# A change to a kernel

A Trainium2 kernel in raw Bass. Each change is traced through the code before it is run; then its result is given, and at the end why.

## The inputs

From the reference program:

~~~python
kernel_name = 'mk_early_fusion_d1_tok_img256_r4_9b449a'
~~~

The reference program's inputs, by name, type and shape:

~~~text
x: float32 [128, 64, 64, 1]
txt: float32 [128, 32, 64]
L0_tok_p_w: float32 [3, 32]
L0_tok_p_b: float32 [32]
L0_tok_fw1: float32 [4, 32, 32, 12, 12, 2]
L0_tok_fw2: float32 [4, 32, 32, 12, 12, 2]
L0_tok_w_w: float32 [4, 32, 32]
L0_tok_w_b: float32 [4, 32]
L0_tok_bn_g: float32 [4, 32]
L0_tok_bn_b: float32 [4, 32]
L0_tok_q_w: float32 [32, 1]
L0_tok_q_b: float32 [1]
L0_attn_E: float32 [64, 256]
L0_attn_Dx: float32 [256, 64]
L0_attn_Dy: float32 [256, 64]
L0_ffn_Wr: float32 [64, 8]
L0_ffn_W1s: float32 [64, 256]
L0_ffn_b1s: float32 [256]
L0_ffn_W2s: float32 [256, 64]
L0_ffn_b2s: float32 [64]
L0_ffn_W1p: float32 [8, 64, 256]
L0_ffn_b1p: float32 [8, 256]
L0_ffn_W2p: float32 [8, 256, 64]
L0_ffn_b2p: float32 [8, 64]
~~~

## The kernel

This version passes the check below. Parts that the changes do not touch are left out, as marked.

~~~python
from contextlib import ExitStack
import numpy as np
import concourse.bass as bass
from concourse import mybir
F32 = mybir.dt.float32
ALU = mybir.AluOpType
ACT = mybir.ActivationFunctionType
AX = mybir.AxisListType
P = 128
S = 64
C = 32
G = P // C
PX = S * S
M1 = M2 = 12
KX = 2 * M1
MODES = M1 * M2
HALF = MODES // 2
CH = 512
NCH = PX // CH
NB = 18
# ... lines 21 to 23 left out
ACC = DCZ + 2
def shape_constants():
# ... lines 26 to 43 left out
    turned = [6 * j + 2 * h + e for j in range(2) for e in range(2) for h in range(3)]
# ... lines 45 to 47 left out
    for g in range(G):
        for s in range(2):
            for a2 in range(2):
                for r in range(4):
                    for b in range(4):
                        p, x = 32 * g + 16 * a2 + 4 * r + b, 16 * r + 4 * (2 * s + a2) + b
                        c, sn = np.cos(ang * x * kx), np.sin(ang * x * kx)
                        for k in range(2):
                            cols, part = slice(16 * k, 16 * k + M1), slice(M1 * k, M1 * k + M1)
                            im = slice(32 + 16 * k, 32 + 16 * k + M1)
# ... lines 58 to 103 left out
def at_least(eng, sem, value):
    if isinstance(value, int) and value <= 0:
        return
    eng.wait_ge(sem, value)
def walk(eng, n, body, head=2):
# ... lines 109 to 123 left out
class Semaphores:
    def __init__(self, ctx, nc):
        def sem(name):
            return ctx.enter_context(nc.semaphore(name))
# ... lines 128 to 145 left out
        self.sp_ready = sem("sp_ready")
        self.sp_out0 = sem("sp_out0")
        self.sp_out1 = sem("sp_out1")
        self.w_in = sem("w_in")
        self.w_tmp = sem("w_tmp")
        self.w_fix = sem("w_fix")
        self.mix_done = sem("mix_done")
        self.mix_low = sem("mix_low")
        self.mix_high = sem("mix_high")
# ... lines 155 to 159 left out
        self.t_ready = sem("t_ready")
        self.um_done = sem("um_done")
        self.uo_ready = sem("uo_ready")
# ... lines 163 to 168 left out
        self.aggr = sem("aggr")
# ... lines 170 to 180 left out
        self.ev_v = sem("ev_v")
# ... lines 182 to 185 left out
        self.wall_in = sem("wall_in")
        self.gw_done = sem("gw_done")
        self.gw_ready = sem("gw_ready")
# ... lines 189 to 195 left out
        self.lx_ready_v = sem("lx_ready_v")
# ... lines 197 to 201 left out
        self.mixw_in = sem("mixw_in")
        self.ms_done = sem("ms_done")
        self.sx_done = sem("sx_done")
# ... lines 205 to 212 left out
        self.lx_ready = sem("lx_ready")
# ... lines 214 to 221 left out
class Chain:
    def __init__(self, eng, sem, base=0):
        self.eng, self.sem, self.base, self.n = eng, sem, base, 0
    def then(self, ins):
        self.n += 1
        ins.then_inc(self.sem, 1)
        self.eng.wait_ge(self.sem, self.base + self.n)
def transform_y(nc, K, ps, vt):
    for t in range(2):
        for a in range(4):
            for g in range(G):
                rows = slice(C * a, C * a + C)
# ... lines 234 to 236 left out
def transform_x(nc, K, ps, at):
    for s in range(2):
        for t in range(2):
            for j in range(2):
                for g in range(G):
                    rows = slice(C * g, C * g + C)
# ... lines 243 to 246 left out
def turn_pixels(nc, vt, px, half, pair):
    def cols(t):
        return t[:, 2 * pair:2 * pair + 2, CH * half:CH * half + CH]
    return nc.vector.transpose(cols(vt), cols(px.rearrange("p (g m) -> p g m", g=G)))
def turn_rows(nc, at, ps, s):
    return nc.vector.transpose(at[:, s], ps[:, 2 * s:2 * s + 2].rearrange("p a (x c) -> p c a x", c=C))
# ... lines 253 to 275 stand in the diff
        for r in range(2):
            for q in range(4):
                k, h = q // 2, q % 2
                rows, at = slice(C * q, C * q + C), 64 * k + C * turn
                src = raw[rows, CH * n:CH * n + CH].rearrange("p (m r) -> p r m", r=2)[:, r if turn == 0 else 1 - r]
                ins = nc.tensor.matmul(ps[at:at + C, h, CH // 2 * r:CH // 2 * r + CH // 2], signed[rows, turn * (1 - r), :], src,
                                       start=True, stop=True)
    return ins
def image_phase(nc, sems, K, images, isp, fw, par, d):
    s = sems
    B = K["images"]
    with ExitStack() as ctx:
        def sb(name, shape):
            return ctx.enter_context(nc.sbuf_tensor("im_" + name, shape, F32))
        px, vt, at, sx = sb("u", [P, PX]), sb("vt", [P, G, 1024]), sb("at", [P, 2, C, 32]), sb("sx", [P, 6, B])
        raw, ct, signed = sb("raw", [P, C * MODES]), sb("ct", [P, 2, HALF]), sb("signed", [P, 2, C])
        lift, rows_x, mid, dc = sb("lift", [4, P]), sb("rows", [P, 4]), sb("mid", [P, 2]), sb("dc", [1, B])
        ps = ctx.enter_context(nc.psum_tensor("im_ps", [P, 2, 4, CH], F32))
        gram, wflat, view = K["gram"], K["mixw"][:, :, :].rearrange("p m r -> p (m r)"), spectra(K)
        block = ctx.enter_context(nc.Block())
        def load_image(eng, a, g):
            img = images.rearrange("(g c) (r a b) y -> a c g r (b y)", g=G, r=4, a=4)
            eng.dma_start(px[C * a:C * a + C, 1024 * g:1024 * g + 1024].rearrange("p (r m) -> p r m", r=4), img[a][:, g])\
                .then_inc((s.u_in0, s.u_in1)[g // 2], 16)
        def load_raw(eng, k, h):
            q = 2 * k + h
            src = fw[k][0].rearrange("i o x y r -> i (o x y r)")[:, C * MODES * h:C * MODES * h + C * MODES]
            eng.dma_start(raw[C * q:C * q + C, :], src).then_inc(s.w_in, 16)
        def store_spectrum(eng, j, done):
            for k in range(2):
                for ri in range(2):
                    at = 64 * j + C * ri + 16 * k
                    eng.dma_start(isp[k, ri].rearrange("(e h x b) -> h x e b", e=6, h=2, x=M1)[j], sx[at:at + M1]).then_inc(done, 16)
        def place_spectrum(eng, part, done):
            cols = slice(HALF * B // 2 * part, HALF * B // 2 * part + HALF * B // 2)
            eng.dma_start(K["xm"][0:P:C, cols], isp.rearrange("k r m -> (k r) m")[:, cols]).then_inc(done, 16)
# ... lines 312 to 317 left out
        def _(eng):
# ... lines 319 to 329 left out
            eng.wait_ge(s.sp_ready, 1)
# ... lines 331 to 345 left out
        def _(act):
# ... lines 347 to 361 left out
            nc.scalar.copy(K["lift_st"][:, :], lifted).then_inc(s.wq_ready, 1)
            nc.scalar.copy(signed[:, 0, 0:4], lifted).then_inc(s.wq_ready, 1)
            nc.scalar.activation(signed[:, 1, 0:4], lifted, ACT.Copy, scale=-1.0).then_inc(s.wq_ready, 1)
            for q in range(4):
                rows = slice(C * q, C * q + C)
                nc.scalar.copy(K["lift_px"][rows, C * q:C * q + 4], lifted[rows]).then_inc(s.wq_ready, 1)
            act.wait_ge(s.u_in0, 128)
            act.wait_ge(s.u_in1, 128)
            nc.scalar.activation(K["mixw"][:, 0:PX // 2, :].rearrange("p m r -> p (m r)"), px[:, :], ACT.Square, accum_out=gram[:, 0:1]).then_inc(s.act_step, 1)
            act.wait_ge(s.act_step, 1)
            for n in range(FOLDS):
                if n == 0:
                    act.wait_ge(s.sp_ready, 1)
                    store_spectrum(act, 1, s.sp_out1)
                act.wait_ge(s.pw_done, n + 1)
                nc.scalar.copy(*fold_out(n, 0)).then_inc(s.pw_ready, 1)
        @block.vector
        def _(dve):
# ... lines 380 to 383 left out
            ve.memset(K["one"][:, :], 1.0).then_inc(s.aggr, 1)
            ve.memset(gram[:, 3:4], 0.0).then_inc(s.aggr, 1)
            ve.memset(K["xm"][:, 2 * HALF * B:], 0.0).then_inc(s.aggr, 1)
# ... lines 387 to 397 left out
            ve.tensor_copy(sx[:, :, :].rearrange("p e (g c) -> p e g c", g=G),
                           ps[:, 1, :, 0:6 * C].rearrange("p g (c e) -> p e g c", e=6)).then_inc(s.sp_ready, 1)
# ... lines 400 to 406 left out
            dve.wait_ge(s.aggr, 3)
            dve.wait_ge(s.sp_ready, 1)
# ... lines 409 to 420 left out
        def _(pe):
# ... lines 422 to 431 left out
            pe.wait_ge(s.w_in, 64)
            pe.wait_ge(s.act_step, 1)
            for n in range(FOLDS):
                if n == 1:
                    pe.wait_ge(s.sp_ready, 1)
# ... lines 437 to 447 left out
    B = K["images"]
# ... lines 449 to 458 left out
def mix_parameters(eng, s, K, par, layer):
    for g in range(G):
        rows = slice(C * g, C * g + C)
        for name in ("w_b", "bn_g", "bn_b"):
            eng.dma_start(K[name][rows, :], par[name][layer].rearrange("(c o) -> c o", o=1)).then_inc(s.par_in, 16)
def channel_weights(eng, s, K, par, layer, slot, done):
    for g in range(G):
        rows = slice(C * g, C * g + C)
        eng.dma_start(K["wbd"][rows, slot, rows], par["w_w"][layer]).then_inc(done, 16)
def dense_weights(eng, s, K, par, layer):
    for q in range(4):
        src = par["w_w"][layer].rearrange("c (o d) -> c o d", o=1).broadcast_to([C, G, C])
        eng.dma_start(K["wall"][C * q:C * q + C, :].rearrange("p (o d) -> p o d", o=G), src).then_inc(s.wall_in, 16)
def mix_scalar(nc, act, s, K, M, first):
    act.wait_ge(s.s_ready, 1)
    acc, junk, yb = K["acc"], M["junk"], M["yb"]
    for n in range(NB):
        nb = n % 2
        act.wait_ge(s.mix_done, n + 1)
        nc.scalar.copy(unit(K, n, 0), yb[:, nb, 0]).then_inc(s.ev_a, 1)
# ... lines 479 to 482 left out
        nc.scalar.activation(junk[:, 0, lo:CH], yb[:, nb, 0, lo:CH], ACT.Square,
                             accum_out=acc[:, Y2 + 2 * n:Y2 + 2 * n + 1]).then_inc(s.ms_done, 1)
        if n == 0:
            nc.scalar.activation(junk[64:P, 0, 0:P], yb[64:P, 0, 0, 0:P], ACT.Square,
                                 accum_out=acc[64:P, Y2 + 2 * NB:Y2 + 2 * NB + 1]).then_inc(s.st_done, 1)
        at_least(act, s.ms_done, 2 * n)
        act.wait_ge(s.ev_v, n + 1)
        nc.scalar.activation(junk[:, 1, :], unit(K, n, 1), ACT.Square,
                             accum_out=acc[:, Y2 + 2 * n + 1:Y2 + 2 * n + 2]).then_inc(s.ms_done, 1)
def mix_vector(nc, dve, s, K, M, first):
    ve = nc.vector
# ... lines 494 to 502 stand in the diff
                                       1.0, 0.0, ALU.mult, ALU.add, acc[rows, at:at + 1])
    for n in range(NB):
        nb = n % 2
        dve.wait_ge(s.mix_done, n + 1)
        ve.tensor_copy(unit(K, n, 1), yb[:, nb, 1]).then_inc(s.ev_v, 1)
# ... lines 508 to 511 left out
        product(n, 0, slice(P if n == 0 else 0, CH), slice(0, P), YZ + 2 * n).then_inc(s.zt_done, 1)
        if n == 0:
            product(n, 0, slice(0, P), slice(64, P), YZ + 2 * NB).then_inc(s.step, 1)
            ve.tensor_copy(zc[:, :], zb[0:C, 0, 0, 0:P]).then_inc(s.step, 1)
            dve.wait_ge(s.step, 2)
            ve.tensor_tensor_reduce(dc[:, :], zc[:, :], zc[:, :], 1.0, 0.0, ALU.mult, ALU.add,
                                    acc[0:C, DCZ + first:DCZ + first + 1]).then_inc(s.step, 1)
            dve.wait_ge(s.step, 3)
            ve.tensor_tensor(dc[:, :], zc[:, :], unit(K, 0, 0)[0:C, 0:P], ALU.add).then_inc(s.step, 1)
        dve.wait_ge(s.ev_v, n + 1)
# ... lines 522 to 524 left out
        product(n, 1, slice(0, CH), slice(0, P), YZ + 2 * n + 1).then_inc(s.zt_done, 1)
        if n == 4:
            dve.wait_ge(s.zt_done, 10)
            for x in range(1, M1):
                at = B * ((x - 1) % 4)
                if x > 4:
                    dve.wait_ge(s.step, x)
                ve.tensor_tensor_reduce(junk[0:64, 3, at:at + B], view[0:64, 0, 0, x], view[0:64, 0, 1, M1 - x], 1.0, 0.0,
# ... lines 533 to 547 stand in the diff
        for j in range(2):
            for r in range(2):
                for k in range(2):
                    rows = slice(64 * k + C * r, 64 * k + C * r + C)
                    at = 64 * j + C * r
                    ins = nc.tensor.matmul(zb[at:at + C, nb, k, :], zw[rows, rows], unit(K, n, j)[rows], start=True, stop=True)
# ... lines 554 to 558 left out
        for x4 in range(4):
            x = 4 * xq + x4
            for j in range(2):
                for r in range(2):
                    for k in range(2):
                        rows = slice(64 * k, 64 * k + 64)
                        at = 64 * j + C * r
# ... lines 566 to 572 stand in the diff
    c = Chain(dve, s.n_step)
    c.then(ve.tensor_tensor(w[:, :], K["acc"][:, :], K["wtab"][:, :], ALU.mult))
    c.then(ve.tensor_reduce(t[:, 0:1], w[:, :], AX.X, ALU.add))
    c.then(ve.bn_stats(st[:, 0:6], K["dc"][:, :]))
    c.then(ve.bn_aggr(st[:, 6:8], st[:, 0:6]))
    if first:
        gram, pst = K["gram"], K["pst"]
        c.then(ve.memset(ones[:, :], 1.0))
# ... lines 581 to 586 stand in the diff
    if first:
        c.then(ve.tensor_tensor(t[:, 9:10], pst[:, 0:1], t[:, 5:6], ALU.mult))
        for q in range(2):
            c.then(ve.tensor_tensor(t[:, 10:11], pst[:, 1 + q:2 + q], t[:, 6 + q:7 + q], ALU.mult))
            c.then(ve.scalar_tensor_tensor(out=t[:, 9:10], in0=t[:, 10:11], scalar=2.0, in1=t[:, 9:10],
                                           op0=ALU.mult, op1=ALU.add))
        c.then(ve.tensor_tensor(t[:, 9:10], t[:, 9:10], pst[:, 0:1], ALU.mult))
        c.then(ve.tensor_tensor(t[:, 2:3], t[:, 2:3], t[:, 9:10], ALU.add))
        for q in range(2):
            c.then(ve.tensor_tensor(t[:, 10:11], pst[:, 1 + q:2 + q], pst[:, 1 + q:2 + q], ALU.mult))
            c.then(ve.tensor_scalar(t[:, 10:11], t[:, 10:11], float(B), None, ALU.mult))
            c.then(ve.tensor_tensor(t[:, 10:11], t[:, 10:11], K["grid_sq"][:, 0:1], ALU.mult))
            c.then(ve.tensor_tensor(t[:, 2:3], t[:, 2:3], t[:, 10:11], ALU.add))
    c.then(ve.tensor_scalar(t[:, 8:9], t[:, 2:3], inv, EPS, ALU.mult, ALU.add))
    c.then(ve.tensor_scalar(t[:, 9:10], t[:, 4:5], 1.0 / PX / PX, None, ALU.mult))
    c.then(ve.tensor_tensor(t[:, 8:9], t[:, 8:9], t[:, 9:10], ALU.add))
    dve.sem_inc(s.aggr, 1)
    dve.wait_ge(s.act_step, 1)
    c.then(ve.reciprocal(t[:, 12:13], t[:, 11:12]))
    c.then(ve.tensor_tensor(scale, t[:, 12:13], K["bn_g"][:, 0:1], ALU.mult))
    c.then(ve.scalar_tensor_tensor(out=t[:, 13:14], in0=t[:, 3:4], scalar=1.0 / PX, in1=K["w_b"][:, 0:1],
                                   op0=ALU.mult, op1=ALU.add))
    c.then(ve.tensor_tensor(t[:, 13:14], K["w_b"][:, 0:1], t[:, 13:14], ALU.subtract))
    c.then(ve.tensor_tensor(t[:, 13:14], t[:, 13:14], scale, ALU.mult))
    c.then(ve.tensor_tensor(bias, K["bn_b"][:, 0:1], t[:, 13:14], ALU.add))
    dve.sem_inc(s.aggr, 1)
def norm_tensor(nc, pe, s, K, first, t, st, ones, ps):
    pe.wait_ge(s.aggr, 1)
    if first:
        nc.tensor.matmul(ps[:, 3:6], ones[:, :], K["gram"][:, 0:3], start=True, stop=True)
    else:
        pe.wait_ge(s.gw_ready, 1)
        nc.tensor.matmul(ps[:, 0:1], K["gw"][:, :], K["one"][:, :], start=True, stop=False)
    nc.tensor.matmul(ps[:, 0:1], K["groupsum"][:, :], t[:, 0:1], start=first, stop=True)
    nc.tensor.matmul(ps[:, 1:3], K["groupsum"][0:C, :], st[:, 6:8], start=True, stop=True).then_inc(s.pe_step, 1)
# ... lines 622 to 644 left out
        block = vt[:, k // 32, C * (k % 32):C * (k % 32) + C]
        ins = nc.tensor.matmul(ps[C * (k % 4):C * (k % 4) + C, :], block, block, start=(k < 4), stop=(k >= P - 4))
    return ins
def modes_window(K, i):
    B = K["images"]
    flat = K["xm"][:, G * i:G * i + 1]
    return bass.AP(flat.tensor, flat.offset, [list(flat.ap[0]), [KX * B, 6], [1, G], [B, 32]])
def turn_spectrum(nc, K, yt, i):
    return nc.vector.transpose(yt[:, :, :, :], modes_window(K, i))
def layer_phase(nc, sems, tag, K, V, n, images, par, fw, layer, scale_bias):
    s = sems
    first = images is not None
    scale, bias = scale_bias
    with ExitStack() as ctx:
        v = ctx.enter_context(nc.sbuf_tensor(f"p_v{tag}", [P, 3, PX], F32))
        vt = ctx.enter_context(nc.sbuf_tensor(f"p_vt{tag}", [P, G, 1024], F32))
        at = ctx.enter_context(nc.sbuf_tensor(f"p_at{tag}", [P, 2, C, 32], F32))
        sp = ctx.enter_context(nc.sbuf_tensor(f"p_sp{tag}", [P, G, 6, 32], F32))
        st = ctx.enter_context(nc.sbuf_tensor(f"p_t{tag}", [P, 2, 16, C, 2], F32))
        yt = ctx.enter_context(nc.sbuf_tensor(f"p_yt{tag}", [P, 6, G, C], F32))
        ps = ctx.enter_context(nc.psum_tensor(f"p_ps{tag}", [P, 2, 4, CH], F32))
        n_w = ctx.enter_context(nc.sbuf_tensor(f"n_w{tag}", [P, ACC], F32))
# ... lines 667 to 672 stand in the diff
        M = mix_buffers(K, ps, vt[:, :, :].rearrange("p g m -> p (g m)"))
        def store_half(eng, i, half):
            b = i % 2
            for a in range(4):
# ... lines 677 to 682 stand in the diff
            def load(i, half):
                at_least(eng, s.um_done, 2 * i - 1 + half if i else 0)
                if first:
                    img = images.rearrange("(n g) (r a b) y -> n g a r (b y)", g=G, r=4, a=4)[i]
# ... lines 687 to 691 left out
            if first:
                mix_parameters(eng, s, K, par, layer)
                for half in range(2):
                    for g in range(G):
# ... lines 696 to 699 left out
            else:
                dense_weights(eng, s, K, par, layer)
                for half in range(2):
                    load(0, half)
                mix_parameters(eng, s, K, par, layer)
                channel_weights(eng, s, K, par, layer, 0, s.w_in)
            eng.wait_ge(s.zed_done, NB)
# ... lines 707 to 723 stand in the diff
                        nc.gpsimd.tensor_copy(view[64 * k:64 * k + 64, :, j, :, G * i:G * i + G],
# ... lines 725 to 735 stand in the diff
                field = v[:, 1 + i % 2].rearrange("p (g m) -> p g m", g=G)
                if i >= 2:
                    act.wait_ge(u_out[2 * (i % 2) + half], 64 * (i // 2))
                    act.wait_ge(s.vt_ready, 4 * (i - 2) + 2 * half + 2)
                act.wait_ge(s.um_done, 2 * i + half + 1)
                for q in range(2):
                    nc.scalar.activation(field[:, 2 * q:2 * q + 2, CH * half:CH * half + CH], ps[:, e, 2 * q:2 * q + 2, :], ACT.Relu,
                                         bias=bias, scale=scale).then_inc(s.uo_ready, 1)
            mix_scalar(nc, act, s, K, M, first)
            act.wait_ge(s.aggr, 2)
            nc.scalar.activation(n_t[:, 11:12], n_t[:, 8:9], ACT.Sqrt).then_inc(s.act_step, 1)
            act.wait_ge(s.aggr, 3)
# ... lines 748 to 756 stand in the diff
            def spectrum_turn(i):
                at_least(dve, s.ix_done, 2 * i)
                turn_spectrum(nc, K, yt, i).then_inc(s.yt_ready, 1)
            def inverse_turn(i):
                for half in range(2):
                    dve.wait_ge(s.ix_done, 2 * i + half + 1)
                    if i >= 1:
                        dve.wait_ge(s.um_done, 2 * (i - 1) + half + 1)
                    turn_inverse(nc, st, ps[:, 1], half).then_inc(s.t_ready, 1)
# ... lines 766 to 770 left out
            def pixels_turn(i, half, pair):
                at_least(dve, s.fy_done, i)
                at_least(dve, s.gm_done, i)
                dve.wait_ge(s.uo_ready, 4 * i + 2 * half + pair + 1)
                turn_pixels(nc, vt, v[:, 1 + i % 2], half, pair).then_inc(s.vt_ready, 1)
            def modes_turn(i):
                dve.wait_ge(s.fx_done, i + 1)
                at_least(dve, s.sx_done, 4 * i)
                turn_modes(nc, sp, ps[:, 0]).then_inc(s.sp_ready, 1)
            def gram_sum(i):
                moments, total = ps[:, 1, 0, 0:C], K["gacc"][:, :]
                dve.wait_ge(s.gm_done, i + 1)
                dve.wait_ge(s.gm_ready, i + 1)
                ve.tensor_tensor(total, total, moments, ALU.add).then_inc(s.gm_ready, 1)
            mix_vector(nc, dve, s, K, M, first)
# ... lines 786 to 807 stand in the diff
                    pixels_turn(i, 0, 1)
                    pixels_turn(i, 1, 0)
                    pixels_turn(i, 1, 1)
# ... lines 811 to 815 left out
        def _(pe):
            depth, weights = (4, K["pwbd"][:, :]) if first else (C, K["wbd"][:, 0, :])
            def pixels(i, half):
                e = half
                pe.wait_ge(u_in[half], 16 * loads * i + 16 * (loads + before))
                if half == 0:
                    at_least(pe, s.sp_ready, i)
                else:
                    pe.wait_ge(s.t_ready, 2 * i + 2)
                    at_least(pe, s.gm_ready, i)
                pe.nop(nofuse=True)
                for a in range(4):
                    for g in range(G):
                        rows, col = slice(C * g, C * g + depth), CH * (4 * half + a)
                        nc.tensor.matmul(ps[C * a:C * a + C, e, g, :], weights[rows, C * g:C * g + C], v[rows, 0, col:col + CH],
                                         start=True, stop=False, skip_group_check=True)
                if half == 0:
                    pe.wait_ge(s.t_ready, 2 * i + 1)
                    pe.nop(nofuse=True)
                inverse_y(nc, K, ps[:, e], st, half).then_inc(s.um_done, 1)
            def spectrum(i):
                pe.wait_ge(s.yt_ready, i + 1)
                if not (isinstance(i, int) and i == 0):
                    pe.wait_ge(s.gm_ready, i)
                    pe.wait_ge(s.uo_ready, 4 * i)
# ... lines 841 to 843 left out
            def y_product(i, more):
                pe.wait_ge(s.vt_ready, 4 * i + 4)
                if more:
                    pe.wait_ge(s.uo_ready, 4 * i + 6)
                else:
                    pe.wait_ge(s.sp_ready, i + 1)
                pe.nop(nofuse=True)
                transform_y(nc, K, ps[:, 0], vt).then_inc(s.fy_done, 1)
            def moments(i, more):
                if more:
                    pe.wait_ge(s.uo_ready, 4 * i + 7)
                else:
                    pe.wait_ge(s.gm_ready, i + 1)
                pe.nop(nofuse=True)
                gram_product(nc, ps[:, 1, 0, 0:C], vt).then_inc(s.gm_done, 1)
            def x_product(i):
# ... lines 860 to 868 stand in the diff
            pe.wait_ge(s.zt_done, 2 * NB)
            spectrum(0)
# ... lines 871 to 886 stand in the diff
    NV = 9
    scale, bias = scale_bias
    with ExitStack() as ctx:
        def sb(name, shape):
            return ctx.enter_context(nc.sbuf_tensor("l_" + name, shape, F32))
        n_w, n_t, n_s, n_1 = sb("nw", [P, ACC]), sb("nt", [P, 16]), sb("ns", [C, 8]), sb("n1", [P, 1])
        w_sp, qs = sb("wsp", [P, C]), sb("qs", [P, 4])
        own, scratch = sb("v", [P, 4, PX]), sb("j", [P, 4 * CH + P])
        ps = ctx.enter_context(nc.psum_tensor("l_ps", [P, 8, CH], F32))
        M = mix_buffers(K, ps[:, :, :].rearrange("p (e b) c -> p e b c", e=2), scratch)
        spare = K["mixw"][:, :, :].rearrange("p m r -> p (m r)")
        pj = spare[:, PX:PX + 9 * CH]
        sj, tx = pj[:, 0:6 * B], pj[:, 6 * B:18 * B]
        xf = K["xm"]
# ... lines 901 to 909 left out
        block = ctx.enter_context(nc.Block())
        @block.gpsimd
        def _(pool):
            nc.gpsimd.memset(L["ones"][:, :], 1.0).then_inc(s.yo_zero, 1)
        @block.sync
        def _(eng):
# ... lines 916 to 926 left out
            with nc.allow_non_contiguous_dma("the last channel weights, turned"):
                for g in range(G):
                    eng.dma_start(L["wt"][:, g, :], d["w_w"][layer].rearrange("c o -> o c")).then_inc(s.const_in, 16)
# ... lines 930 to 943 left out
        def _(act):
            mix_scalar(nc, act, s, K, M, False)
            act.wait_ge(s.aggr, 2)
            nc.scalar.activation(n_t[:, 11:12], n_t[:, 8:9], ACT.Sqrt).then_inc(s.act_step, 1)
            for k in range(0, 9, 2):
                act.wait_ge(s.pj_done, k + 1)
                nc.scalar.copy(lines(k), ps[:, k % 7, :].rearrange("p (x b) -> p x b", b=B)).then_inc(s.pj_ready, 1)
            act.wait_ge(s.pj_ready, 5)
            act.wait_ge(s.pj_ready_v, 4)
            for t in range(4):
                cols = slice(3 * B * (t % 2), 3 * B * (t % 2) + 3 * B)
                act.dma_start(project[t // 2][:, :, cols], pj[C * t:C * t + 4, :].rearrange("p (x m) -> p x m", x=M1)).then_inc(s.pj_out, 16)
            act.wait_ge(s.pj_out, 64)
            src = project.rearrange("k (j r) x m -> k j r x m", j=2)
            for j in range(2):
                for r in range(2):
                    for k in range(2):
                        at = 64 * j + KX * r + M1 * k
                        act.dma_start(sj[at:at + M1, :], src[k, j, r]).then_inc(s.pj_in, 16)
            for half in range(2):
                act.wait_ge(s.lx_done, half + 1)
                nc.scalar.copy(tx[:, 3 * B * half:3 * B * half + 3 * B], ps[:, half, 0:3 * B]).then_inc(s.lx_ready, 1)
            act.wait_ge(s.lx_ready, 2)
            act.wait_ge(s.lx_ready_v, 2)
            act.dma_start(spread, tx).then_inc(s.lx_out, 16)
            act.wait_ge(s.lx_out, 16)
            src = spread.rearrange("(t a x) (k m) -> a t k x m", t=2, a=4, k=M2)
            for a in range(4):
                for t in range(2):
                    at = 32 * a + M2 * t
                    act.dma_start(sy[at:at + M2, :].rearrange("p (x m) -> p x m", x=16), src[a, t]).then_inc(s.lx_in, 16)
            for k in range(0, 8, 2):
                act.wait_ge(s.sum_done, k + 1)
                nc.scalar.activation(hb[:, CH * k:CH * k + CH], ps[:, k, :], ACT.Identity, bias=qs[:, 3:4]).then_inc(s.hq_ready, 1)
        @block.vector
# ... lines 979 to 984 stand in the diff
            norm_vector(nc, dve, s, K, B, False, scale_bias, n_w, n_t, n_s, n_1, ps[:, 0, :])
            dve.wait_ge(s.const_in, 16 * 13)
            ve.tensor_tensor(qs[:, 0:1], scale, L["q4"][:, :], ALU.mult).then_inc(s.wq_ready, 1)
# ... lines 988 to 999 left out
            for half in range(2):
                dve.wait_ge(s.lx_done, half + 1)
                ve.tensor_copy(tx[:, 3 * B * (2 + half):3 * B * (3 + half)], ps[:, 2 + half, 0:3 * B]).then_inc(s.lx_ready_v, 1)
# ... lines 1003 to 1007 left out
        def _(pe):
# ... lines 1009 to 1014 left out
            nc.tensor.matmul(ps[:, 7, 1:2], L["ones"][:, :], qs[0:C, 1:2], start=True, stop=True).then_inc(s.wq_done, 1)
# ... lines 1016 to 1048 left out
            def spectra_rows():
                pe.wait_ge(s.lx_in, 128)
                pe.nop(nofuse=True)
                for r in range(4):
                    for b in range(4):
                        for a in range(4):
                            rows, at = slice(32 * a, 32 * a + 2 * M2), B * (4 * r + b)
# ... lines 1056 to 1058 left out
            pe.wait_ge(s.lx_ready, 2)
            pe.wait_ge(s.lx_ready_v, 2)
# ... lines 1061 to 1067 left out
def operator(nc, ctx, sems, d, h_img):
    B = d["x"].shape[0]
    n = B // G
    layers = d["w_w"].shape[0]
# ... lines 1072 to 1078 stand in the diff
        "gacc": sb("gacc", [P, C]), "wall": sb("wall", [P, P]), "gw": sb("gw", [C, P]), "one": sb("one", [C, 1]),
    }
    names = ("dfty", "dftx", "idftx", "idfty", "groupsum", "wtab", "grid_sq")
    for name in names:
        K[name] = sb(name, list(d[name].shape))
    K["grid_px"] = d["grid_px"]
    sb_t = sb("scale_bias", [P, 2])
    scale_bias = (sb_t[:, 0:1], sb_t[:, 1:2])
    V = nc.dram_tensor("field", (n, P, PX), F32).ap()
    isp = nc.dram_tensor("image_spectrum", (2, 2, 2 * HALF * B), F32).ap()
    project = nc.dram_tensor("projected_spectrum", (2, 4, M1, 6 * B), F32).ap()
    spread = nc.dram_tensor("projected_rows", (P, 12 * B), F32).ap()
    par = {"w_w": d["w_w"], "w_b": d["w_b"], "bn_g": d["bn_g"], "bn_b": d["bn_b"]}
    images = d["x"].rearrange("b x y o -> b x (y o)")
    s = sems
    fw = (d["fw1"], d["fw2"])
    for name, shape in (("lift_px", [P, P]), ("lift_st", [P, 4])):
        K[name] = sb(name, shape)
    image_phase(nc, s, K, images, isp, fw, par, d)
    end_phase(nc, s)
    layer_phase(nc, s, "_0", K, V, n, images, par, fw, 0, scale_bias)
# ... lines 1100 to 1115 left out
    ve = nc.vector
# ... lines 1117 to 1121 left out
    chain.then(ve.scalar_tensor_tensor(out=w[:, 1], in0=w[:, 1], scalar=0.25, in1=w[:, 1], op0=ALU.mult, op1=ALU.mult))
# ... lines 1123 to 1126 left out
def token_norm_phase(nc, sems, W, h_img, txt, d, le_dram):
    s = sems
    h = W["e"]
    T, B, D = h.shape
    halves = (slice(0, B // 2), slice(B // 2, B))
    with ExitStack() as ctx:
        le = ctx.enter_context(nc.sbuf_tensor("t_le", [T, B, D], F32))
        w = ctx.enter_context(nc.sbuf_tensor("t_w", [T, 6, B], F32))
        raw = ctx.enter_context(nc.sbuf_tensor("t_raw", [P, 2, 2, D], F32))
        rawy = ctx.enter_context(nc.sbuf_tensor("t_rawy", [P, 2, D], F32))
        rawe = ctx.enter_context(nc.sbuf_tensor("t_rawe", [D, 2, P], F32))
        ps = ctx.enter_context(nc.psum_tensor("t_ps", [P, 6, P], F32))
        block = ctx.enter_context(nc.Block())
        @block.sync
        def _(eng):
            for half, done in zip(halves, (s.in_a, s.in_b)):
                eng.dma_start(h[0:S, half], h_img.rearrange("n g (t d) -> t (n g) d", d=D)[:, half]).then_inc(done, 16)
                eng.dma_start(h[S:T, half], txt.rearrange("b t d -> t b d")[:, half]).then_inc(done, 16)
            for side in range(2):
                eng.dma_start(raw[:, :, side], d["Dx"].rearrange("(q p) d -> p q d", p=P)).then_inc(s.w_in, 16)
            eng.dma_start(rawy[:, :, :], d["Dy"].rearrange("(q p) d -> p q d", p=P)).then_inc(s.w_in, 16)
            eng.dma_start(rawe[:, :, :], d["E"].rearrange("d (q n) -> d q n", q=2)).then_inc(s.w_in, 16)
            eng.dma_start(W["decay"][:, :], d["decay"]).then_inc(s.const_in, 16)
            eng.wait_ge(s.const_in, 16)
            for g, half in enumerate(halves):
                eng.wait_ge(s.aggr, 7 + g)
# ... lines 1153 to 1155 left out
        def _(pe):
            pe.wait_ge(s.w_in, 64)
# ... lines 1158 to 1165 left out
        def _(act):
            for g, half in enumerate(halves):
                act.wait_ge(s.aggr, 1 + g)
                nc.scalar.activation(le[:, half], h[:, half], ACT.Square).then_inc(s.act_step, 1)
            for g, half in enumerate(halves):
                act.wait_ge(s.aggr, 3 + g)
                nc.scalar.activation(w[:, 4, half], w[:, 3, half], ACT.Sqrt).then_inc(s.act_step, 1)
            for g, half in enumerate(halves):
                act.wait_ge(s.aggr, 5 + g)
                nc.scalar.activation(w[:, 5, half], w[:, 2, half], ACT.Sqrt).then_inc(s.act_step, 1)
        @block.vector
        def _(dve):
# ... lines 1178 to 1184 left out
            for half, done in zip(halves, (s.in_a, s.in_b)):
                dve.wait_ge(done, 32)
# ... lines 1187 to 1189 left out
                dve.sem_inc(s.aggr, 1)
            for g, half in enumerate(halves):
# ... lines 1192 to 1194 left out
                dve.sem_inc(s.aggr, 1)
            for g, half in enumerate(halves):
# ... lines 1197 to 1203 left out
                dve.sem_inc(s.aggr, 1)
                c.then(ve.tensor_tensor(h[:, half], h[:, half], spread_over(w1, D), ALU.mult))
            for g, half in enumerate(halves):
# ... lines 1207 to 1209 left out
                dve.sem_inc(s.aggr, 1)
def expert_weights(nc, eng, X, d, done):
    D = d["Wr"].shape[0]
    E = X["w1"].shape[1] - 1
    for half in range(2):
        rows = slice(D * half, D * half + D)
        eng.dma_start(X["w1"][rows, 0, :], d["W1s"]).then_inc(done, 16)
        eng.dma_start(X["w1"][rows, 1:, :], d["W1p"].rearrange("e d f -> d e f")).then_inc(done, 16)
        eng.dma_start(X["units"][rows, :], d["eye"][0:D, 0:D]).then_inc(done, 16)
    eng.dma_start(X["w2"][:, 0], d["W2s"].rearrange("(t p) d -> p t d", p=P)).then_inc(done, 16)
# ... lines 1220 to 1225 left out
def update_phase(nc, sems, W, X, d, usum):
    s = sems
    T, B, D = W["e"].shape
    n, CT = B // 8, 4 * T
    with ExitStack() as ctx:
# ... lines 1231 to 1235 left out
        block = ctx.enter_context(nc.Block())
# ... lines 1237 to 1241 left out
        def _(pe):
            def turned(i):
# ... lines 1244 to 1269 left out
                        ins = nc.tensor.matmul(image_pairs(pr[at:at + 32, i // 2 % 2, 0:CT]), W["ones"][:, :], tokens_of(i, h, q),
                                               start=(q == 0), stop=(q == 1))
# ... lines 1272 to 1319 left out
    B, T = usum.shape
# ... lines 1321 to 1325 left out
        block = ctx.enter_context(nc.Block())
# ... lines 1327 to 1360 left out
def attention_phase(nc, sems, W, h_img, txt, coef, le_dram, e2t_dram):
    s = sems
    T, B, D = W["e"].shape
    NB = 8
# ... lines 1365 to 1367 left out
    with ExitStack() as ctx:
        def sb(name, shape):
            return ctx.enter_context(nc.sbuf_tensor("at_" + name, shape, F32))
# ... lines 1371 to 1381 left out
        st = sb("st", [T, 3 * NB, 6])
# ... lines 1383 to 1390 left out
        block = ctx.enter_context(nc.Block())
# ... lines 1392 to 1469 left out
        def _(dve):
# ... lines 1471 to 1496 left out
            def outputs(k, par, q):
                for hh in range(2):
                    cols = slice(HT * hh, HT * hh + HT)
# ... lines 1500 to 1612 left out
def gate_phase(nc, sems, W, d, gates):
    s = sems
    T, B, D = W["e"].shape
    E = 8
    with ExitStack() as ctx:
        def sb(name, shape):
            return ctx.enter_context(nc.sbuf_tensor("g_" + name, shape, F32))
        p, q, first, tmp = (sb(x, [T, B, E]) for x in ("p", "q", "first", "tmp"))
# ... lines 1621 to 1629 left out
        block = ctx.enter_context(nc.Block())
# ... lines 1631 to 1710 left out
def expert_phase(nc, sems, W, X, out, e2t_dram, gates):
    s = sems
    T, B, D = W["e"].shape
    E, NB = 8, 4
    n, CT = B // NB, NB * T
    TILES = 2 * (E + 1)
    with ExitStack() as ctx:
        def sb(name, shape, dt=F32):
            return ctx.enter_context(nc.sbuf_tensor("x_" + name, shape, dt))
# ... lines 1720 to 1728 left out
        block = ctx.enter_context(nc.Block())
# ... lines 1730 to 1843 left out
def tokens(nc, ctx, sems, d, h_img, out):
    B, L, D = d["txt"].shape
    T = S + L
    def sb(name, shape, c=ctx):
        return c.enter_context(nc.sbuf_tensor("w_" + name, shape, F32))
# ... lines 1849 to 1855 left out
    E, F = d["W1p"].shape[0], d["W1p"].shape[2]
# ... lines 1857 to 1881 left out
    B = d["x"].shape[0]
# ... lines 1883 to 1897 left out
    B, L, D = inputs["txt"].shape
# ... lines 1899 to 1908 left out
~~~

## The check

Each version is built for the chip and then run in the instruction-level simulator with its race detector on. The run must end, and the outputs must be finite and agree with the reference within bounds. A version can fail by a data race, a semaphore race, a deadlock, NaN or inf, wrong values, a read of memory that it has not written, or a refusal by the build. The simulator fills memory that was never written with NaN and refuses most reads of bytes that still belong to an earlier tile. The race detector takes semaphore waits and drains, with what follows from them, as order. Queue order serves between TensorE's matmuls and transposes, except in the row-tile case below; on another engine it does not order a compute instruction's write after an earlier compute instruction's read, whatever the distance. It also counts as data races, when nothing orders them, two engines on one PSUM bank and 32-partition quadrant, reads included; two matmuls from different row tiles of one tiling mode into one bank and quadrant; and two Pool instructions in which different Q7 cores both read or both write the same 16 partitions, the cores being counted from each operand's start partition. A wait on an engine's compute instruction covers its earlier compute instructions. Most reads of SBUF or PSUM bytes last written under another tensor's name are refused, padding included.

## Change 1, to the kernel above

~~~diff
--- before.py
+++ after.py
@@ -253,23 +253,19 @@
 def turn_modes(nc, sp, ps):
     return nc.vector.transpose(sp[:, :, :, :], ps[:, :, 0:6 * C].rearrange("p g (c k) -> p g k c", k=6))
 PIECES = 16
-def turn_weights(eng, done, K, piece, earlier=None):
-    w, tmp, base = K["mixw"], K["mixtmp"], 3 * (piece if earlier is None else earlier)
+def turn_weights(eng, done, K, piece):
+    w = K["mixw"]
     k, t = piece // PIECES, piece % PIECES
-    rows = slice(64 * k + C, 64 * k + 2 * C)
     size = C * MODES // PIECES
-    re, im = (w[rows, size * t:size * t + size, j] for j in range(2))
-    at_least(eng, done, base)
-    eng.tensor_copy(tmp[rows, :], re).then_inc(done, 1)
-    eng.wait_ge(done, base + 1)
-    eng.tensor_scalar(re, im, -1.0, None, ALU.mult).then_inc(done, 1)
-    eng.wait_ge(done, base + 2)
-    eng.tensor_copy(im, tmp[rows, :]).then_inc(done, 1)
-    eng.wait_ge(done, base + 3)
-def load_weights(eng, done, K, fw, layer, block):
-    k = block // 2
-    src = fw[k][layer].rearrange("i o x y r -> i (o x y) r")
-    eng.dma_start(K["mixw"][C * block:C * block + C], src).then_inc(done, 16)
+    cols = slice(size * t, size * t + size)
+    rows, turned = slice(64 * k, 64 * k + C), slice(64 * k + C, 64 * k + 2 * C)
+    eng.tensor_scalar(w[turned, cols, 0], w[rows, cols, 1], -1.0, None, ALU.mult).then_inc(done, 1)
+    eng.tensor_copy(w[turned, cols, 1], w[rows, cols, 0]).then_inc(done, 1)
+def load_weights(eng, done, K, fw, layer, part):
+    k, size = part // (PIECES // 2), 2 * C * MODES // PIECES
+    cols = slice(size * (part % (PIECES // 2)), size * (part % (PIECES // 2)) + size)
+    src = fw[k][layer].rearrange("i o x y r -> i (o x y) r")[:, cols]
+    eng.dma_start(K["mixw"][64 * k:64 * k + C, cols], src).then_inc(done, 16)
 FOLDS = C * MODES // CH
 def fold_weights(nc, ps, signed, raw, n):
     for turn in range(2):
@@ -494,9 +490,6 @@
     B = K["images"]
     acc, dc, junk, zc, yb, zb, view = K["acc"], K["dc"], M["junk"], M["zc"], M["yb"], M["zb"], spectra(K)
     ve.memset(acc[:, :], 0.0).then_inc(s.s_ready, 1)
-    if not first:
-        dve.wait_ge(s.gw_done, 1)
-        ve.tensor_tensor(K["gw"][:, :], zb[0:C, 1, 1, 0:P], K["wall"][0:C, :], ALU.mult).then_inc(s.gw_ready, 1)
     dve.wait_ge(s.s_ready, 1)
     def product(n, k, cols, rows, at):
         return ve.tensor_tensor_reduce(junk[rows, 2 + k, cols], zb[rows, n % 2, k, cols], unit(K, n, k)[rows, cols],
@@ -533,15 +526,10 @@
                                         ALU.mult, ALU.add, acc[0:64, PAIR + x - 1:PAIR + x]).then_inc(s.step, 1)
 def mix_tensor(nc, pe, s, K, M, first):
     yb, zb, wv, view = M["yb"], M["zb"], M["wv"], spectra(K)
-    if not first:
-        pe.wait_ge(s.wall_in, 64)
-        nc.tensor.matmul(zb[0:C, 1, 1, 0:P], K["gacc"][:, :], K["wall"][:, :], start=True, stop=True).then_inc(s.gw_done, 1)
     zw = K["pwbd"][:, :] if first else K["wbd"][:, 1, :]
     for n in range(NB):
         k6, xq, nb = n // 3, n % 3, n % 2
         at_least(pe, s.zt_done, 2 * (n - 1))
-        if n == 1 and not first:
-            pe.wait_ge(s.gw_ready, 1)
         if n == 2:
             pe.wait_ge(s.step, 4)
         pe.nop(nofuse=True)
@@ -566,7 +554,14 @@
                         ins = nc.tensor.matmul(yb[at:at + C, nb, k, P * x4:P * x4 + P], wv[rows, x, 6 * j + k6, r],
                                                view[rows, k6, j, x, :], start=True, stop=True)
         ins.then_inc(s.mix_done, 1)
-def norm_vector(nc, dve, s, K, B, first, scale_bias, w, t, st, ones, ps):
+    if not first:
+        pe.wait_ge(s.wall_in, 64)
+        pe.wait_ge(s.ev_v, NB - 1)
+        nc.tensor.matmul(yb[0:C, 0, 1, 0:P], K["gacc"][:, :], K["wall"][:, :], start=True, stop=True).then_inc(s.gw_done, 1)
+def gram_weights(nc, dve, s, K, product):
+    dve.wait_ge(s.gw_done, 1)
+    nc.vector.tensor_tensor(K["gw"][:, :], product, K["wall"][0:C, :], ALU.mult).then_inc(s.gw_ready, 1)
+def norm_vector(nc, dve, s, K, B, first, scale_bias, w, t, st, ones, ps, between=None):
     ve = nc.vector
     scale, bias = scale_bias
     inv = 1.0 / (B * PX)
@@ -581,6 +576,8 @@
         c.then(ve.scalar_tensor_tensor(out=gram[:, 0:1], in0=gram[:, 3:4], scalar=-1.0 / PX, in1=gram[:, 0:1],
                                        op0=ALU.mult, op1=ALU.add))
     dve.sem_inc(s.aggr, 1)
+    if between is not None:
+        between()
     dve.wait_ge(s.pe_step, 1)
     width = 6 if first else 3
     c.then(ve.tensor_copy(t[:, 2:2 + width], ps[:, 0:width]))
@@ -667,6 +664,7 @@
         n_t = ctx.enter_context(nc.sbuf_tensor(f"n_t{tag}", [P, 16], F32))
         n_s = ctx.enter_context(nc.sbuf_tensor(f"n_s{tag}", [C, 8], F32))
         n_1 = ctx.enter_context(nc.sbuf_tensor(f"n_1{tag}", [P, P if first else 1], F32))
+        w_in = [s.mixw_in, s.w_tmp, s.mix_low, s.mix_high]
         u_in, u_out = [s.u_in0, s.u_in1], [s.u_out0, s.u_out1, s.u_out2, s.u_in2]
         loads, before = (2, 4) if first else (1, 0)
         view = spectra(K)
@@ -677,6 +675,9 @@
                 rows, cols = slice(C * a, C * a + C), slice(CH * half, CH * half + CH)
                 field = V[i].rearrange("(g c) (h a m) -> a h c g m", g=G, a=4, h=2)[a, half]
                 eng.dma_start(field, v[rows, 1 + b].rearrange("p (g m) -> p g m", g=G)[:, :, cols]).then_inc(u_out[2 * b + half], 16)
+        def last_modes(j, k):
+            return (view[64 * k:64 * k + 64, :, j, :, G * (n - 1):G * n],
+                    sp[64 * j:64 * j + 64, :, :, 16 * k:16 * k + M1].rearrange("p g k x -> p k x g"))
         block = ctx.enter_context(nc.Block())
         @block.sync
         def _(eng):
@@ -707,17 +708,21 @@
             channel_weights(eng, s, K, par, layer + 1, 1, s.next_in)
             eng.wait_ge(s.mix_done, NB)
             for i in range(n):
-                if i < 4:
-                    load_weights(eng, s.mixw_in, K, fw, layer + 1, i)
+                if i < PIECES:
+                    at_least(eng, s.w_fix, 4 * (i - 3))
+                    load_weights(eng, w_in[i % 4], K, fw, layer + 1, i)
                 if i + 1 < n:
                     load(i + 1, 0)
                     load(i + 1, 1)
+                for half in range(2):
+                    eng.wait_ge(s.uo_ready, 4 * i + 2 * half + 2)
+                    store_half(eng, i, half)
             eng.wait_ge(s.next_in, 64)
             for b in range(4):
                 eng.wait_ge(u_out[b], 64 * len(range(b // 2, n, 2)))
         @block.gpsimd
         def _(pool):
-            for i in range(n):
+            for i in range(n - 1):
                 pool.wait_ge(s.sp_ready, i + 2)
                 for j in range(2):
                     for k in range(2):
@@ -725,11 +730,11 @@
                                               sp[64 * j:64 * j + 64, :, :, 16 * k:16 * k + M1].rearrange("p g k x -> p k x g"))\
                             .then_inc(s.sx_done, 1)
                 pool.wait_ge(s.sx_done, 4 * i + 4)
-                if i == 3:
-                    pool.wait_ge(s.mixw_in, 64)
-                if 3 <= i < 3 + PIECES:
-                    for piece in range(2 * (i - 3), 2 * (i - 3) + 2):
+                if 1 <= i < 1 + PIECES:
+                    pool.wait_ge(w_in[(i - 1) % 4], 16 * ((i - 1) // 4 + 1))
+                    for piece in range(2 * (i - 1), 2 * (i - 1) + 2):
                         turn_weights(pool, s.w_fix, K, piece)
+                    pool.wait_ge(s.w_fix, 4 * i)
         @block.scalar
         def _(act):
             def evict(i, e, half):
@@ -748,9 +753,9 @@
             for i in range(n):
                 evict(i, 0, 0)
                 evict(i, 1, 1)
-                act.wait_ge(s.uo_ready, 4 * i + 4)
-                store_half(act, i, 0)
-                store_half(act, i, 1)
+            act.wait_ge(s.sp_ready, n + 1)
+            for k in range(2):
+                nc.scalar.copy(*last_modes(1, k)).then_inc(s.lx_ready, 1)
         @block.vector
         def _(dve):
             ve = nc.vector
@@ -786,22 +791,29 @@
             dve.wait_ge(s.ev_a, NB)
             dve.wait_ge(s.ev_v, NB)
             spectrum_turn(0)
+            if not first:
+                gram_weights(nc, dve, s, K, M["yb"][0:C, 0, 1, 0:P])
             dve.wait_ge(s.zt_done, 2 * NB)
             dve.wait_ge(s.ms_done, 2 * NB)
             dve.wait_ge(s.par_in, 16 * 12)
-            norm_vector(nc, dve, s, K, G * n, first, scale_bias, n_w, n_t, n_s, n_1, ps[:, 0, 0])
+            norm_vector(nc, dve, s, K, G * n, first, scale_bias, n_w, n_t, n_s, n_1, ps[:, 0, 0], lambda: inverse_turn(0))
             ve.memset(K["gacc"][:, :], 0.0).then_inc(s.gm_ready, 1)
             dve.sem_inc(s.sp_ready, 1)
-            inverse_turn(0)
             spectrum_turn(1)
             for i in range(n + 1):
                 if i >= 1:
                     rows_turn(i - 1)
-                    gram_sum(i - 1)
+                    if i < n:
+                        gram_sum(i - 1)
                 if i < n:
                     pixels_turn(i, 0, 0)
                 if i >= 1:
                     modes_turn(i - 1)
+                if i == n:
+                    dve.wait_ge(s.sp_ready, n + 1)
+                    for k in range(2):
+                        ve.tensor_copy(*last_modes(0, k)).then_inc(s.lx_ready_v, 1)
+                    gram_sum(n - 1)
                 if i + 1 < n:
                     inverse_turn(i + 1)
                 if i < n:
@@ -860,9 +872,9 @@
                 pe.wait_ge(s.a2_ready, 2 * i + 2)
                 pe.nop(nofuse=True)
                 transform_x(nc, K, ps[:, 0], at).then_inc(s.fx_done, 1)
-            def forward(i, more):
-                y_product(i, more)
-                moments(i, more)
+            def forward(i):
+                y_product(i, True)
+                moments(i, True)
                 x_product(i)
             mix_tensor(nc, pe, s, K, M, first)
             pe.wait_ge(s.ms_done, 2 * NB)
@@ -871,16 +883,18 @@
             norm_tensor(nc, pe, s, K, first, n_t, n_s, n_1, ps[:, 0, 0])
             if not first:
                 pe.wait_ge(s.w_in, 64)
-            pe.wait_ge(s.t_ready, 1)
+            pe.wait_ge(s.aggr, 2)
             pixels(0, 0)
             pixels(0, 1)
             spectrum(1)
             with pe.Fori(1, n) as i:
                 pixels(i, 0)
                 pixels(i, 1)
-                forward(i - 1, True)
+                forward(i - 1)
                 spectrum(i + 1)
-            forward(n - 1, False)
+            y_product(n - 1, False)
+            x_product(n - 1)
+            moments(n - 1, False)
 def last_phase(nc, sems, K, L, V, n, par, layer, scale_bias, d, h_img, project, spread):
     s = sems
     B = G * n
@@ -979,6 +993,7 @@
         def _(dve):
             ve = nc.vector
             mix_vector(nc, dve, s, K, M, False)
+            gram_weights(nc, dve, s, K, M["yb"][0:C, 0, 1, 0:P])
             dve.wait_ge(s.zt_done, 2 * NB)
             dve.wait_ge(s.ms_done, 2 * NB)
             dve.wait_ge(s.par_in, 16 * 12)
@@ -1072,7 +1087,7 @@
     def sb(name, shape, c=ctx):
         return c.enter_context(nc.sbuf_tensor("k_" + name, shape, F32))
     K = {
-        "mixw": sb("mixw", [P, C * MODES, 2]), "mixtmp": sb("mixtmp", [P, C * MODES // PIECES]), "xm": sb("xm", [P, (2 * HALF + 8) * B]), "images": B,
+        "mixw": sb("mixw", [P, C * MODES, 2]), "xm": sb("xm", [P, (2 * HALF + 8) * B]), "images": B,
         "wbd": sb("wbd", [P, 2, P]), "pwbd": sb("pwbd", [P, P]), "pst": sb("pst", [P, 4]), "gram": sb("gram", [P, 4]),
         "w_b": sb("w_b", [P, 1]), "bn_g": sb("bn_g", [P, 1]), "bn_b": sb("bn_b", [P, 1]),
         "acc": sb("acc", [P, ACC]), "dc": sb("dc", [C, P]),
~~~

### Trace

1. The diff, hunk by hunk.
   - `turn_weights`: two Pool instructions per piece, rows `64k..+32` to `64k+32..+64` of `mixw`; `mixtmp` goes. `load_weights`: 16 parts of 576 columns.
   - `mix_vector`/`mix_tensor`: the early `gw` product in `zb[0:C,1,1]` goes. A matmul after the loop writes `yb[0:C,0,1,0:P]`; `gram_weights` reads it on DVE.
   - `norm_vector`: a `between` hook.
   - `layer_phase`: `w_in` of four semaphores, `last_modes`; the sync queue takes the stores; Pool runs `n - 1` trips and turns two pieces per trip; ACT and DVE copy the last modes.
   - DVE: `inverse_turn(0)` moves into the hook; the last `gram_sum` moves later.
   - PE: waits `aggr` 2 instead of `t_ready` 1; the tail becomes y, x, moments.
   - `last_phase`: calls `gram_weights`. `operator`: `mixtmp` dropped.

2. Values of the weights. The old code copied both row blocks, then put -im in slot 0 and re in slot 1 of the upper block. The new lines write `w[turned, cols, 0]` from -`w[rows, cols, 1]` and `w[turned, cols, 1]` from `w[rows, cols, 0]`: the same values. Neither instruction reads what the other writes, so no wait is owed between them.

3. Do parts and pieces match? Part p covers k = p//8, columns 576·(p%8), width 576. Pieces 2p and 2p+1 have k = 2p//16 = p//8 and columns 288·(2p%16) onward. They match for p = 0, 7, 8, 15. The products use `P` columns of `view[..., :]`, so B = 128 and n = 32; Pool trips 1 to 16 lie inside range(31). All 32 pieces are turned.

4. Are the load semaphores ambiguous? Load i increments `w_in[i % 4]`. Pool trip i waits for `w_in[(i-1)%4]` at 16·((i-1)//4+1). Load 4 waits `w_fix` 4, which Pool reaches after trip 1, and trip 1 waited for load 0 on that semaphore. Load 15 waits 48, after trip 12, which consumed load 11. Only one load per semaphore is ever in flight, as the Trainium skill's DMA page asks. The first load comes after `mix_done` NB, so PE has finished reading `mixw`, and Pool inherits that order through the DMA.

5. Pool core rule. Both turns read from start 64k and write from start 64k+32, so a given 16 partitions are always met by the same core index. The mode copies touch `xm` and `sp`, other memory. Operands are SBUF, legal for Pool.

6. The `gw` product. Could bank `yb[:,0,1]` still be in use? Even trips write it, the last being n = 16. The reader is `ve.tensor_copy(unit(K, n, 1), yb[:, nb, 1]).then_inc(s.ev_v, 1)`, and PE waits `ev_v` NB-1 = 17, the value after n = 16. Trip 17 uses nb = 1. ACT's printed reads of `yb` are in plane 0. DVE reads only after `gw_done`, and inherits `wall_in` through it. The bank is next written by `pixels(0,0)`, after `norm_tensor` waited `gw_ready`. `gacc` is zeroed by the same DVE after `gw_done`. The read in `last_phase` follows the same waits; its lines 1009 to 1014 on PE are left out.

7. Does the hook deadlock? DVE issues `spectrum_turn(0)`, `gram_weights`, then norm up to `aggr` 1, then `inverse_turn(0)` waiting `ix_done` 1 and 2. PE runs the gw matmul, waits `ms_done` and `zt_done`, runs `spectrum(0)`, which needs only `yt_ready` 1, and then `norm_tensor`. `ix_done` therefore arrives without needing norm's later steps. `inverse_turn` reads `ps[:,1]`, norm writes `ps[:,0,0]`: other banks. `Chain` counts `n_step`, which the hook does not touch.

8. Losing `pe.wait_ge(s.t_ready, 1)`. It kept `pixels(0,0)` from overwriting bank 0 before DVE copied the norm sums. `aggr` 2 is raised after the chain has waited on that copy, and after DVE waited `ev_a`, `ev_v` and `ms_done` in full. So banks 0 to 3 are free. `pixels` itself still waits `t_ready` 1 before `inverse_y`, and `t_ready` 2 before writing `ps[:,1]`.

9. Stores on sync. `evict` gives two increments per half, so 4i+2 and 4i+4 are exact. `evict(2)` waits `u_out` 64, from store 0. For non-first layers, store half 0 of `V[i]` goes out after `pixels(i,0)`, which waited `u_in[0]`; load half 1 may still be outstanding, but it belongs to the other column half by the `(h a m)` layout. The load's own lines are left out.

10. Does the sync order close a cycle? Trip i waits `w_fix` 4(i-3): Pool trip i-3 needs `sp_ready` i-1, that is `modes_turn(i-3)`, from PE trip i-2, whose field was loaded in sync trip i-3. Then `load(i+1)` needs `pixels(i)`, whose field came in trip i-1. `evict(i)` needs store i-2, already issued. For i = 31, no load follows and the stores wait 126 and 128, both reached by `evict`. No cycle.

11. The last modes. `sp_ready` is 1 from `sem_inc` plus one per `modes_turn`, so n+1 means `modes_turn(n-1)`. That turn waited `sx_done` 4(n-1), met by the n-1 Pool trips. Shapes are [64, 6, 12, 4] both sides. ACT takes j = 1, DVE j = 0; bytes are disjoint, and DVE waits for its own transpose, which the Trainium skill's VectorE page requires. Readers of column n-1 in `spectrum_turn` precede it in the printed DVE order and are covered by the `sp_ready` wait.

12. PE tail. `x_product(n-1)` needs `a2_ready` 2n from `rows_turn(n-1)`, which DVE issues first at i = n. `modes_turn(n-1)` needs `fx_done` n, now before moments. `moments` waits `gm_ready` n, given by `gram_sum(n-2)` at i = n-1. `gram_sum(n-1)` comes last and waits `gm_done` n. Moments write bank 4 while `modes_turn` reads `ps[:,0]`: no collision. The eviction of `ps[:,1]` is covered by `spectrum(n)` waiting `uo_ready` 4n.

13. Leftovers. `lx_ready` and `lx_ready_v` end at 2 with no wait in the phase, as `gm_ready`'s last increment does; `last_phase` waits on them from zero, so they rest on `end_phase`, whose lines are left out. Any other use of `mixtmp` or of `mix_low` in the layer is not printed. SBUF shrinks.

14. Weighing: no step led to a failure. The riskiest new access is the gw matmul into `yb[:,0,1]`, closed by `pe.wait_ge(s.ev_v, NB - 1)` and `gw_ready`. The remaining doubt lies in unprinted lines around semaphore resets and loads. The forecast is that the version should pass.

Verdict before the run: it passes the check (chance of passing: 80 in 100).

### Result

The version passed the check. It also gave the right result on a Trainium2 chip.

## Why change 1 passed

A near version failed with a data race:

~~~text
RaceCondition: Serialization hazard (Pool instruction with Q7 core 0 writing SBUF partitions 32-47 then Pool instruction with Q7 core 2 writing SBUF partitions 32-47): the earlier instruction is Pool instruction #22 and engine Pool is only synchronized with Pool instructions through #17 when the current instruction issues; two Q7 cores both reading, or both writing, the same 16 SBUF partitions at the same time can corrupt data and hang the Pool engine (seen on trn2 hardware). Make the Pool engine wait for the earlier instruction's completion before it issues the current one.
Earlier instruction:
[cut]
~~~

From that version to this one:

~~~diff
--- before.py
+++ after.py
@@ -665,4 +665,5 @@
         n_s = ctx.enter_context(nc.sbuf_tensor(f"n_s{tag}", [C, 8], F32))
         n_1 = ctx.enter_context(nc.sbuf_tensor(f"n_1{tag}", [P, P if first else 1], F32))
+        w_in = [s.mixw_in, s.w_tmp, s.mix_low, s.mix_high]
         u_in, u_out = [s.u_in0, s.u_in1], [s.u_out0, s.u_out1, s.u_out2, s.u_in2]
         loads, before = (2, 4) if first else (1, 0)
@@ -709,5 +710,6 @@
             for i in range(n):
                 if i < PIECES:
-                    load_weights(eng, s.mixw_in, K, fw, layer + 1, i)
+                    at_least(eng, s.w_fix, 4 * (i - 3))
+                    load_weights(eng, w_in[i % 4], K, fw, layer + 1, i)
                 if i + 1 < n:
                     load(i + 1, 0)
@@ -729,8 +731,9 @@
                             .then_inc(s.sx_done, 1)
                 pool.wait_ge(s.sx_done, 4 * i + 4)
-                if 2 <= i < 2 + PIECES:
-                    pool.wait_ge(s.mixw_in, 16 * (i - 1))
-                    for piece in range(2 * (i - 2), 2 * (i - 2) + 2):
+                if 1 <= i < 1 + PIECES:
+                    pool.wait_ge(w_in[(i - 1) % 4], 16 * ((i - 1) // 4 + 1))
+                    for piece in range(2 * (i - 1), 2 * (i - 1) + 2):
                         turn_weights(pool, s.w_fix, K, piece)
+                    pool.wait_ge(s.w_fix, 4 * i)
         @block.scalar
         def _(act):
~~~

The change could most easily have broken on Pool, between one trip's weight turns and the next trip's mode copies. `turn_weights` writes `w[turned, cols, ...]` from start partition 64k + 32, as the old code did, so with k = 0 core 0 writes partitions 32-47. What the change takes out of `turn_weights` is its waits, the closing `eng.wait_ge(done, base + 3)` among them. The mode copy writes `view[64 * k:64 * k + 64, ...]` from start 64k, so with k = 0 core 2 writes partitions 32-47. That the tensors differ, `mixw` and `xm`, does not matter: the hazard concerns the partitions that two cores write.

Copies before turns are ordered by `pool.wait_ge(s.sx_done, 4 * i + 4)`. Turns before the next copies are ordered by the added `pool.wait_ge(s.w_fix, 4 * i)`. Each trip makes two pieces of two increments, so the total after trip i is 4i, and the wait covers all turns issued.

The near version lacks that line after the turn loop. Its message names core 0 writing 32-47, then core 2 writing 32-47, with Pool synchronized only through #17 when the earlier instruction is #22. Of the printed Pool instructions, only a k = 0 turn has core 0 write 32-47 and only a k = 0 mode copy has core 2 write them, so the pair is a k = 0 turn and the next trip's k = 0 copy. The deciding rule is in the check and the message: cores counted from the operand's start, and a wait or an explicit drain needed between such writes.

The trace in hindsight. The forecast was right, but the decisive risk was closed for a wrong reason. Step 5's conclusion is false: "The mode copies touch `xm` and `sp`, other memory" does not close the hazard. On partitions 32-47 the turn uses core 0 and the mode copy core 2, so "always met by the same core index" holds only among the turns. The true closing lines are the `w_fix` and `sx_done` waits on Pool.

Step 14 therefore names the gw matmul as riskiest and leaves out this access. Step 6's bank placement rests on the left-out `mix_buffers`; steps 9 and 13 rest on left-out load and `end_phase` lines. Step 11 speaks of the printed DVE order, but only `spectrum_turn(0)` and `spectrum_turn(1)` are printed; the later calls stand in left-out lines. The pass settles those doubts for the check; the separate chip run gave the right result.

To carry over. When a change removes waits around Pool work or moves an operand's start partition, compare its core for each 16 partitions with every neighbouring Pool instruction, whichever tensor is touched, and where different cores both read or both write the same 16, find a wait on completion or a drain in both directions, across loop trips too.
